# Ordering of the tensor engine's stand-in increments for the units skipped in the first and last rounds of the batch pipeline

A Trainium2 kernel in raw Bass, reviewed for correctness before it was run.

## The reference

~~~python
import numpy as np
import jax
import jax.numpy as jnp
def _softmax(x, axis=-1):
    return jax.nn.softmax(x, axis=axis)
def _gelu(x):
    return jax.nn.gelu(x, approximate=True)
def _silu(x):
    return jax.nn.silu(x)
def _sigmoid(x):
    return jax.nn.sigmoid(x)
def _layernorm(x, axis=-1, eps=1e-05):
    m = jnp.mean(x, axis=axis, keepdims=True)
    v = jnp.var(x, axis=axis, keepdims=True)
    return (x - m) / jnp.sqrt(v + eps)
def _scatter_add(tgt, idx, src, axis=0):
    return tgt.at[idx].add(src)
def _segment_sum(src, seg, n):
    return jax.ops.segment_sum(src, seg, n)
kernel_name = 'mk_prb_d2_jaxref_r8_a9221c'
def setup_inputs(seed: int=0):
    np.random.seed(seed)
    _w = jnp.asarray
    def _L0_attn_setup():
        import jax, jax.numpy as jnp
        import numpy as np
        B, S, D, H = (2, 256, 256, 16)
        HD = D // H
        SCALE = 1.0 / np.sqrt(D).astype(np.float32)
        key = jax.random.key(seed)
        k1, k2, k3 = jax.random.split(key, 3)
        x = jax.random.normal(k1, (B, S, D), dtype=jnp.float32)
        W_qkv = jax.random.normal(k2, (3 * D, D), dtype=jnp.float32) * (1.0 / np.sqrt(D))
        W_proj = jax.random.normal(k3, (D, D), dtype=jnp.float32) * (1.0 / np.sqrt(D))
        return {'x': x, 'W_qkv': W_qkv, 'W_proj': W_proj}
    _L0_attn_in = _L0_attn_setup()
    def _L0_ffn_setup():
        import jax, jax.numpy as jnp
        import numpy as np
        HIDDEN = 256
        INTER = 688
        LUT_SIZE = 16
        def _ghost_linear(x, idx, lut):
            w = lut[idx]
            return jnp.einsum('bsh,oh->bso', x, w)
        key = jax.random.key(seed)
        k_x, k_lut, k_g, k_u, k_d = jax.random.split(key, 5)
        x = jax.random.normal(k_x, (2, 512, HIDDEN), dtype=jnp.float32)
        lut = jax.random.normal(k_lut, (LUT_SIZE,), dtype=jnp.float32) * 0.02
        gate_idx = jax.random.randint(k_g, (INTER, HIDDEN), 0, LUT_SIZE, dtype=jnp.int32)
        up_idx = jax.random.randint(k_u, (INTER, HIDDEN), 0, LUT_SIZE, dtype=jnp.int32)
        down_idx = jax.random.randint(k_d, (HIDDEN, INTER), 0, LUT_SIZE, dtype=jnp.int32)
        return {'x': x, 'lut': lut, 'gate_idx': gate_idx, 'up_idx': up_idx, 'down_idx': down_idx}
    _L0_ffn_in = _L0_ffn_setup()
    def _L1_attn_setup():
        import jax, jax.numpy as jnp
        import numpy as np
        import math
        H = 256
        NH = 16
        HD = H // NH
        THETA = 10000.0
        def rotate_half(x):
            x1, x2 = (x[..., :HD // 2], x[..., HD // 2:])
            return jnp.concatenate((-x2, x1), axis=-1)
        def rope_tables(seq_len, dtype):
            inv_freq = 1.0 / THETA ** (np.arange(0, HD, 2, dtype=np.float32) / HD)
            t = np.arange(seq_len, dtype=np.float32)
            freqs = np.einsum('i,j->ij', t, inv_freq)
            emb = np.concatenate((freqs, freqs), axis=-1)
            return (jnp.asarray(np.cos(emb), dtype), jnp.asarray(np.sin(emb), dtype))
        key = jax.random.key(seed)
        ks = jax.random.split(key, 5)
        B, S = (2, 256)
        scale = 1.0 / math.sqrt(H)
        return {'hidden_states': jax.random.normal(ks[0], (B, S, H), jnp.float32), 'Wq': jax.random.normal(ks[1], (H, H), jnp.float32) * scale, 'Wk': jax.random.normal(ks[2], (H, H), jnp.float32) * scale, 'Wv': jax.random.normal(ks[3], (H, H), jnp.float32) * scale, 'Wo': jax.random.normal(ks[4], (H, H), jnp.float32) * scale}
    _L1_attn_in = _L1_attn_setup()
    def _L1_ffn_setup():
        import jax, jax.numpy as jnp
        import numpy as np
        E = 8
        K = 2
        C = 256
        I = 176
        IS = I * 2
        B, T = (2, 256)
        key = jax.random.key(seed)
        ks = jax.random.split(key, 9)
        s = 0.02
        return {'x': jax.random.normal(ks[0], (B, T, C), dtype=jnp.float32), 'gate_w': jax.random.normal(ks[1], (E, C), dtype=jnp.float32) * s, 'w1': jax.random.normal(ks[2], (E, I, C), dtype=jnp.float32) * s, 'w2': jax.random.normal(ks[3], (E, I, C), dtype=jnp.float32) * s, 'w3': jax.random.normal(ks[4], (E, C, I), dtype=jnp.float32) * s, 'sw1': jax.random.normal(ks[5], (IS, C), dtype=jnp.float32) * s, 'sw2': jax.random.normal(ks[6], (IS, C), dtype=jnp.float32) * s, 'sw3': jax.random.normal(ks[7], (C, IS), dtype=jnp.float32) * s}
    _L1_ffn_in = _L1_ffn_setup()
    _d = {'L0_attn_x': _L0_attn_in['x'], 'L0_attn_W_qkv': _L0_attn_in['W_qkv'], 'L0_attn_W_proj': _L0_attn_in['W_proj'], 'L0_ffn_lut': _L0_ffn_in['lut'], 'L0_ffn_gate_idx': _L0_ffn_in['gate_idx'], 'L0_ffn_up_idx': _L0_ffn_in['up_idx'], 'L0_ffn_down_idx': _L0_ffn_in['down_idx'], 'L1_attn_Wq': _L1_attn_in['Wq'], 'L1_attn_Wk': _L1_attn_in['Wk'], 'L1_attn_Wv': _L1_attn_in['Wv'], 'L1_attn_Wo': _L1_attn_in['Wo'], 'L1_ffn_gate_w': _L1_ffn_in['gate_w'], 'L1_ffn_w1': _L1_ffn_in['w1'], 'L1_ffn_w2': _L1_ffn_in['w2'], 'L1_ffn_w3': _L1_ffn_in['w3'], 'L1_ffn_sw1': _L1_ffn_in['sw1'], 'L1_ffn_sw2': _L1_ffn_in['sw2'], 'L1_ffn_sw3': _L1_ffn_in['sw3']}
    _x0 = _d['L0_attn_x']
    _d['L0_attn_x'] = jax.random.normal(jax.random.fold_in(jax.random.key(seed), 1), (16, 256, 256), dtype=_x0.dtype)
    del _x0
    return _d
def reference(L0_attn_x, L0_attn_W_qkv, L0_attn_W_proj, L0_ffn_lut, L0_ffn_gate_idx, L0_ffn_up_idx, L0_ffn_down_idx, L1_attn_Wq, L1_attn_Wk, L1_attn_Wv, L1_attn_Wo, L1_ffn_gate_w, L1_ffn_w1, L1_ffn_w2, L1_ffn_w3, L1_ffn_sw1, L1_ffn_sw2, L1_ffn_sw3):
    def _L0_attn_ref(x, W_qkv, W_proj):
        import jax, jax.numpy as jnp
        import numpy as np
        B, S, D, H = (2, 256, 256, 16)
        HD = D // H
        SCALE = 1.0 / np.sqrt(D).astype(np.float32)
        b, s, d = x.shape
        qkv = x @ W_qkv.T
        q, k, v = jnp.split(qkv, 3, axis=-1)
        q = q.reshape(b, s, H, HD).transpose(0, 2, 1, 3)
        k = k.reshape(b, s, H, HD).transpose(0, 2, 1, 3)
        v = v.reshape(b, s, H, HD).transpose(0, 2, 1, 3)
        attn = jnp.einsum('bhqd,bhkd->bhqk', q, k) * SCALE
        causal = jnp.tril(jnp.ones((s, s), dtype=bool))
        attn = jnp.where(causal[None, None], attn, -jnp.inf)
        probs = jax.nn.softmax(attn, axis=-1)
        out = jnp.einsum('bhqk,bhkd->bhqd', probs, v)
        out = out.transpose(0, 2, 1, 3).reshape(b, s, d)
        return out @ W_proj.T
    def _L0_ffn_ref(x, lut, gate_idx, up_idx, down_idx):
        import jax, jax.numpy as jnp
        import numpy as np
        HIDDEN = 256
        INTER = 688
        LUT_SIZE = 16
        def _ghost_linear(x, idx, lut):
            w = lut[idx]
            return jnp.einsum('bsh,oh->bso', x, w)
        gate = _ghost_linear(x, gate_idx, lut)
        up = _ghost_linear(x, up_idx, lut)
        h = jax.nn.silu(gate) * up
        return _ghost_linear(h, down_idx, lut)
    def _L1_attn_ref(hidden_states, Wq, Wk, Wv, Wo):
        import jax, jax.numpy as jnp
        import numpy as np
        import math
        H = 256
        NH = 16
        HD = H // NH
        THETA = 10000.0
        def rotate_half(x):
            x1, x2 = (x[..., :HD // 2], x[..., HD // 2:])
            return jnp.concatenate((-x2, x1), axis=-1)
        def rope_tables(seq_len, dtype):
            inv_freq = 1.0 / THETA ** (np.arange(0, HD, 2, dtype=np.float32) / HD)
            t = np.arange(seq_len, dtype=np.float32)
            freqs = np.einsum('i,j->ij', t, inv_freq)
            emb = np.concatenate((freqs, freqs), axis=-1)
            return (jnp.asarray(np.cos(emb), dtype), jnp.asarray(np.sin(emb), dtype))
        B, S, _ = hidden_states.shape
        def proj(W):
            y = jnp.einsum('bsh,oh->bso', hidden_states, W)
            return y.reshape(B, S, NH, HD).transpose(0, 2, 1, 3)
        q, k, v = (proj(Wq), proj(Wk), proj(Wv))
        cos, sin = rope_tables(S, hidden_states.dtype)
        cos, sin = (cos[None, None], sin[None, None])
        q = q * cos + rotate_half(q) * sin
        k = k * cos + rotate_half(k) * sin
        scores = jnp.einsum('bhqd,bhkd->bhqk', q, k) / math.sqrt(HD)
        causal = jnp.triu(jnp.ones((S, S), bool), k=1)
        scores = jnp.where(causal, -jnp.inf, scores)
        attn = jax.nn.softmax(scores, axis=-1)
        out = jnp.einsum('bhqk,bhkd->bhqd', attn, v)
        out = out.transpose(0, 2, 1, 3).reshape(B, S, H)
        return jnp.einsum('bsh,oh->bso', out, Wo)
    def _L1_ffn_ref(x, gate_w, w1, w2, w3, sw1, sw2, sw3):
        import jax, jax.numpy as jnp
        import numpy as np
        E = 8
        K = 2
        C = 256
        I = 176
        IS = I * 2
        B, T = (2, 256)
        Bq, Tq, Cq = x.shape
        xf = x.reshape(-1, Cq)
        logits = xf @ gate_w.T
        probs = jax.nn.softmax(logits.astype(jnp.float32), axis=-1)
        topk_p, topk_i = jax.lax.top_k(probs, K)
        comb = (jax.nn.one_hot(topk_i, E, dtype=jnp.float32) * topk_p[..., None]).sum(axis=1).astype(x.dtype)
        h1 = jnp.einsum('nc,eic->eni', xf, w1)
        h2 = jnp.einsum('nc,eic->eni', xf, w2)
        h = jax.nn.silu(h1) * h2
        eo = jnp.einsum('eni,eci->enc', h, w3)
        y = jnp.einsum('enc,ne->nc', eo, comb).reshape(Bq, Tq, Cq)
        sh = jax.nn.silu(xf @ sw1.T) * (xf @ sw2.T) @ sw3.T
        return y + sh.reshape(Bq, Tq, Cq)
    x = L0_attn_x
    xn = _layernorm(x, axis=-1)
    x = x + _L0_attn_ref(xn, L0_attn_W_qkv, L0_attn_W_proj) + _L0_ffn_ref(xn, L0_ffn_lut, L0_ffn_gate_idx, L0_ffn_up_idx, L0_ffn_down_idx)
    xn = _layernorm(x, axis=-1)
    x = x + _L1_attn_ref(xn, L1_attn_Wq, L1_attn_Wk, L1_attn_Wv, L1_attn_Wo) + _L1_ffn_ref(xn, L1_ffn_gate_w, L1_ffn_w1, L1_ffn_w2, L1_ffn_w3, L1_ffn_sw1, L1_ffn_sw2, L1_ffn_sw3)
    return x
_drawn_inputs = setup_inputs
def setup_inputs(seed=0):
    import zlib
    import numpy as np
    out = dict(_drawn_inputs(seed))
    spreads = {}
    factors = {'L1_ffn_gate_w': 8.0,
     'L1_ffn_w1': 8.0,
     'L1_ffn_w2': 8.0,
     'L1_ffn_w3': 8.0,
     'L1_ffn_sw1': 3.022,
     'L1_ffn_sw2': 2.993,
     'L1_ffn_sw3': 2.992}
    for name, (base, spread) in spreads.items():
        noise = np.random.default_rng([zlib.crc32(name.encode()), seed]).standard_normal(out[name].shape)
        drawn = base * np.exp(spread * noise) if base else spread * noise
        out[name] = jnp.asarray(drawn.astype(out[name].dtype))
    for name, factor in factors.items():
        out[name] = (out[name] * factor).astype(out[name].dtype)
    return out
~~~

## The kernel before

This version read memory that it had not written, or went out of bounds:

~~~text
RuntimeError: Attempt to read data for psum tensor paira (id: 1) accessed memory that's partially uninitialized
~~~

Parts that the change does not touch are left out, as marked.

~~~python
from contextlib import ExitStack
import numpy as np
import concourse.bass as bass
from concourse import mybir
F32 = mybir.dt.float32
F32R = mybir.dt.float32r
BF16 = mybir.dt.bfloat16
I32 = mybir.dt.int32
U32 = mybir.dt.uint32
ALU = mybir.AluOpType
ACT = mybir.ActivationFunctionType
AX = mybir.AxisListType
P = 128
B = 16
S = 256
D = 256
KT = D // P
BLK = S // P
H = 16
HD = D // H
NPAIR = H // 2
LUT = 16
INTER = 688
NE = 8
EI = 176
SI = 352
T0 = -(-INTER // P)
TS = -(-SI // P)
TE = NE * EI // P
NF = (T0, TS + TE)
SCALE = (1.0 / 16.0, 1.0 / 4.0)
EPS = 1e-5
GU_TILE = KT * 2 * P
N_GU0, N_DN0 = T0 * GU_TILE, T0 * D
N_GU1, N_DN1 = NF[1] * GU_TILE, NF[1] * D
N_QKV, N_WO, N_ROT, N_RT = KT * 3 * D, KT * D, KT * 2 * D, KT * P
N_STREAM = N_QKV + N_RT + N_GU1
STREAM_CHUNK = N_STREAM // B
LATE_CHUNK = 512
SLOT = STREAM_CHUNK
N_SLOTS = 5
LUT_PIECE = 1024
LUT_PIECES = [("A", 0, 1024), ("A", 1024, 1024), ("A", 2048, 1024), ("C", 0, 1024), ("C", 1024, 512)]
LATE = [("B", c, N_DN1 + c) for c in range(0, N_QKV, LATE_CHUNK)] \
    + [("A", c, c) for c in range(0, N_GU0, LATE_CHUNK)] + [("A", N_GU0, N_GU0)]
N_LATE_B = N_QKV // LATE_CHUNK
LATE_SLOTS = 3
N_CONST, N_CONST_SET = 6, 6
def late_for_dn(f):
    return N_LATE_B + (f * D) // LATE_CHUNK + 1
PREV = ("NM", "ST", "TR", "OT", "PROJ")
NEXT = ("LNS", "LNN")
def steps_of(kind):
    return lambda *js: [(kind, j) for j in js]
ST, STK, MAX, F = (steps_of(kind) for kind in ("ST", "STK", "MAX", "F"))
STEPS = (
# ... lines 57 to 65 left out
UNIT_KINDS = ("X", "NM", "QK", "ROT", "TR", "V", "VR", "OT", "LT", "CT", "CB0", "CB1", "CB2", "MAX")
UNITS = [[u for u in steps if (u[0] if isinstance(u, tuple) else u) in UNIT_KINDS or (u[0] == "ST" and u[1] < NPAIR)]
         for steps in STEPS]
assert all(len(u) % 2 == 0 for u in UNITS)
CREDIT = 3
# ... lines 71 to 77 left out
def build(nc, x_in, w0_lin, idx0, lut_in, w1_stream, w1_late, rope_in, ident_in, mask_in, esel_in, iota_in, y_out):
    x1 = nc.dram_tensor("x1_scratch", (B, BLK, P, D), F32, kind="Internal").ap()
    src = (x_in.rearrange("b (k p) d -> b p k d", p=P), x1.rearrange("b k p d -> b p k d"))
    dst = (x1.rearrange("b k p d -> b p k d"), y_out.rearrange("b (k p) d -> b p k d", p=P))
    with ExitStack() as ctx:
        def sb(name, shape, dt=F32):
            return ctx.enter_context(nc.sbuf_tensor(name, shape, dt))
        counters = []
        def counter(name, per, by=1):
            c = Counter(ctx.enter_context(nc.semaphore(name)), per, by)
            counters.append(c)
            return c
        def sem(name):
            return ctx.enter_context(nc.semaphore(name))
# ... lines 92 to 96 left out
        GU = (wA[:, :, 0:N_GU0].rearrange("p s (f k g c) -> p s f k g c", f=T0, k=KT, g=2),
              wD[:, :, N_QKV + N_RT:].rearrange("p s (f k g c) -> p s f k g c", f=NF[1], k=KT, g=2))
        DN = (wC[:, :, :].rearrange("p s (f c) -> p s f c", f=T0), wA[:, :, :].rearrange("p s (f c) -> p s f c", f=NF[1]))
        QKV = (wB[:, :, :].rearrange("p s (k c) -> p s k c", k=KT), wD[:, :, 0:N_QKV].rearrange("p s (k c) -> p s k c", k=KT))
        WO = (wA[:, :, N_GU0:].rearrange("p s (k c) -> p s k c", k=KT), wB[:, :, N_ROT:].rearrange("p s (k c) -> p s k c", k=KT))
        ROTW = wB[:, :, 0:N_ROT].rearrange("p s (k c) -> p s k c", k=KT)
        RTW = wD[:, :, N_QKV:N_QKV + N_RT].rearrange("p s (k c) -> p s k c", k=KT)
# ... lines 104 to 144 left out
        esum = sb("esum", [P, BLK])
        rsum = sb("rsum", [P, BLK])
        sel0 = sb("sel0", [P, BLK, NE])
        sel1 = sb("sel1", [P, BLK, NE])
        comb = sb("comb", [P, BLK, 40])
        combT = sb("combT", [40, S], F32R)
        pair = [ctx.enter_context(nc.psum_tensor(f"pair{n}", [P, 2, 512], F32)) for n in "ab"]
        pv = ctx.enter_context(nc.psum_tensor("pv", [P, 2, S], F32))
        acc = ctx.enter_context(nc.psum_tensor("acc", [P, BLK, D], F32))
        gu = [ctx.enter_context(nc.psum_tensor(f"gu{n}", [P, 2, S], F32)) for n in range(2)]
        unit_ready = counter("unit_ready", (len(UNITS[0]), len(UNITS[1])))
        pair_done = [counter(f"pair_done_{n}", (len(UNITS[0]) // 2, len(UNITS[1]) // 2)) for n in "ab"]
        ln_stats = counter("ln_stats", (4, 4))
        ln_rstd = counter("ln_rstd", (2, 2))
        xn_done = counter("xn_done", (1, 1))
        x_hi = counter("x_hi", (1, 1))
        qk_hi = counter("qk_hi", (1, 1))
        qk_lo = counter("qk_lo", (0, 1))
        rope_sum = counter("rope_sum", (0, 1))
        stk_loaded = [counter(f"stk_loaded{n}", (6, 6), 16) for n in range(4)]
        nm_loaded = counter("nm_loaded", (2, 2), 16)
        masked = counter("masked", (8, 8))
        pv_done = counter("pv_done", (8, 8))
        pv_out = counter("pv_out", (4, 4))
        den_done = counter("den_done", (1, 1))
        o_hi = counter("o_hi", (1, 1))
        gu_ready = counter("gu_ready", NF)
        tanh_done = counter("tanh_done", NF)
        gate_done = counter("gate_done", NF)
        hid_done = counter("hid_done", NF)
        weighted = counter("weighted", (0, TE))
        h_hi = counter("h_hi", NF)
        h_lo = counter("h_lo", NF)
        dn_done = counter("dn_done", NF)
        acc_ready = counter("acc_ready", (1, 1))
        y_done = counter("y_done", (1, 1))
        top_step = counter("top_step", (0, 11))
        exps_done = counter("exps_done", (0, 2))
        comb_done = counter("comb_done", (0, 4))
        comb_hi = counter("comb_hi", (0, 1))
        MADE_BY = {
            "PE": (unit_ready, pv_done, gu_ready, dn_done, acc_ready),
            "ACT": (x_hi, qk_hi, o_hi, tanh_done, h_hi, exps_done, comb_hi),
            "DVE": (pair_done[0], pair_done[1], ln_stats, xn_done, qk_lo, pv_out, den_done, gate_done, hid_done,
                    h_lo, y_done, top_step, comb_done),
            "POOL": (ln_rstd, rope_sum, masked, weighted),
            "SP": (*stk_loaded, nm_loaded),
        }
        assert sorted(id(c) for v in MADE_BY.values() for c in v) == sorted(id(c) for c in counters)
        x_loaded = [sem(f"x_loaded{n}") for n in range(2)]
        y_stored = [sem(f"y_stored{n}") for n in range(2)]
        raw_loaded = [sem(f"raw_loaded{n}") for n in range(2)]
        raw_hi, raw_lo = sem("raw_hi"), sem("raw_lo")
        late_loaded = [sem(f"late_loaded{n}") for n in range(LATE_SLOTS)]
        late_hi, late_lo = sem("late_hi"), sem("late_lo")
        const_loaded, const_hi, const_set = sem("const_loaded"), sem("const_hi"), sem("const_set")
        w0_loaded, w0_hi, w0_lo = sem("w0_loaded"), sem("w0_hi"), sem("w0_lo")
        idx_loaded = [sem(f"idx_loaded{n}") for n in range(2)]
        lut_step = sem("lut_step")
        dve_passed, pool_passed, sp_passed = sem("dve_passed"), sem("pool_passed"), sem("sp_passed")
        def prime(eng, who):
            for c in MADE_BY[who]:
                eng.sem_inc(c.handle, CREDIT * c.by)
        def wait(eng, c, layer, b, k):
            eng.wait_ge(c.handle, c.at(layer, b, k))
        def alone(eng, passed):
            eng.sem_inc(passed, 1)
        def unit(layer, what):
            j = UNITS[layer].index(what)
            return j, j % 2, j // 2
        def unit_filled(eng, rnd, what):
            wait(eng, unit_ready, *rnd, unit(rnd[0], what)[0] + 1)
        def unit_read(eng, rnd, what):
            _, p, turn = unit(rnd[0], what)
            wait(eng, pair_done[p], *rnd, turn + 1)
        def banks_free(eng, rnd, what):
            _, p, turn = unit(rnd[0], what)
            wait(eng, pair_done[p], *rnd, turn)
        def banks(rnd, what):
            return pair[unit(rnd[0], what)[1]]
        def read_out(rnd, what):
            return pair_done[unit(rnd[0], what)[1]].handle
        def stored_two_before(layer, b, n):
            return (b - n) * (16 // 2) + 16 * (1 + layer * (B // 2))
        def loaded_by(layer, b, n):
            return (b - n) * (16 // 2) + 16 * (1 + layer * (B // 2))
        def walk(eng, step, left_out=None):
            def go(rnd, prev, own, nxt):
                for s in STEPS[rnd[0]]:
                    kind, j = s if isinstance(s, tuple) else (s, None)
                    batch = prev if kind in PREV else nxt if kind in NEXT else own
                    if batch is not None:
                        step(rnd, s, kind, j, batch)
                    elif left_out is not None and s in UNITS[rnd[0]]:
                        left_out(rnd, s)
            for layer in range(2):
                go((layer, 0), (0, B - 1, 1) if layer else None, (layer, 0, 0), (layer, 1, 1))
                with eng.Fori(0, B // 2 - 1) as i:
                    for n in (1, 0):
                        b = i * 2 + (2 - n)
                        go((layer, b), (layer, b - 1, 1 - n), (layer, b, n), (layer, b + 1, 1 - n))
                go((layer, B - 1), (layer, B - 2, 0), (layer, B - 1, 1), None if layer else (1, 0, 0))
            go((1, B), (1, B - 1, 1), None, None)
        def last_of_layer0(layer, b):
            return layer == 0 and isinstance(b, int) and b == B - 1
        def dram_batch(view, b):
            return view[bass.ds(b, 1)].rearrange("a p k d -> (a p) k d")
        def flat(t, n, dt=None):
            dims = " ".join("abcde"[:len(t.shape) - 1])
            v = t[tuple(slice(None) for _ in t.shape)]
            v = v.rearrange(f"p {dims} -> p ({dims})") if len(t.shape) > 2 else v
            v = v[:, 0:n]
            return v.bitcast(dt) if dt is not None else v
        def store(w):
            return {"A": wA, "B": wB, "C": wC}[w]
        def late_slot(c):
            s = 2 + c % LATE_SLOTS
            return big[:, s * SLOT:s * SLOT + LATE_CHUNK]
        def idx_slot(c, n):
            return flat(split, 2048, I32)[:, (c % 2) * LUT_PIECE:(c % 2) * LUT_PIECE + n]
        block = ctx.enter_context(nc.Block())
        @block.sync
        def _(sp):
            prime(sp, "SP")
            for n in range(2):
                sp.sem_inc(y_stored[n], 16)
            sp.dma_start(xt[:, 0, :, :], dram_batch(src[0], 0)).then_inc(x_loaded[0], 16)
            sp.dma_start(lut[:, :], lut_in.partition_broadcast(P)).then_inc(const_loaded, 16)
            sp.dma_start(ident[:, :], ident_in).then_inc(const_loaded, 16)
            sp.dma_start(th[:, 0, :], mask_in).then_inc(const_loaded, 16)
            sp.dma_start(rope[:, :, :], rope_in).then_inc(const_loaded, 16)
            sp.dma_start(iota[:, :], iota_in).then_inc(const_loaded, 16)
            sp.dma_start(flat(prob, TE * P)[0:64], esel_in).then_inc(const_loaded, 16)
            for c, (_, _, n) in enumerate(LUT_PIECES):
                if c >= 2:
                    sp.wait_ge(lut_step, 2 * LUT * (c - 1))
                sp.dma_start(idx_slot(c, n), idx0[:, c * LUT_PIECE:c * LUT_PIECE + n]).then_inc(idx_loaded[c % 2], 16)
                if c == 1:
                    sp.dma_start(big[:, 0:N_QKV], w0_lin[:, 0:N_QKV]).then_inc(w0_loaded, 16)
                    sp.dma_start(big[:, N_QKV:N_QKV + N_WO], w0_lin[:, N_QKV:]).then_inc(w0_loaded, 16)
            sp.wait_ge(w0_lo, 2 + len(LUT_PIECES))
            def stack_rows(jj):
                for r in range(2):
                    p0 = 32 * jj + 16 * r
                    for c, parts in enumerate((slice(1, 3), slice(0, 3, 2), slice(1, 4, 2))):
                        q0 = 64 * r + 16 * c
                        sp.dma_start(stkf[q0:q0 + 16, :, 2 * jj:2 * jj + 2, :], split[p0:p0 + 16, parts, :, :])\
                            .then_inc(stk_loaded[jj].handle, 16)
            def load_x(layer, b, n):
                sp.wait_ge(y_stored[n], stored_two_before(layer, b, n))
                alone(sp, sp_passed)
                sp.dma_start(xt[:, n, :, :], dram_batch(src[layer], b)).then_inc(x_loaded[n], 16)
            def step(rnd, s, kind, j, batch):
                layer, b, n = batch
                if kind == "NM":
                    unit_read(sp, rnd, s)
                    for r in range(2):
                        sp.dma_start(stkf[64 * r + 48:64 * r + 49, 0, :, :], nmT[8 * r:8 * r + 8, :])\
                            .then_inc(nm_loaded.handle, 16)
                elif kind == "STK":
                    if j == 0:
                        if layer == 0:
                            unit_read(sp, rnd, "QK")
                        else:
                            wait(sp, qk_lo, layer, b, 1)
                        alone(sp, sp_passed)
                    unit_filled(sp, rnd, ("ST", 2 * j + 1))
                    stack_rows(j)
                elif kind == "RAW":
                    sp.wait_ge(raw_lo, b + 1)
                    alone(sp, sp_passed)
                    sp.dma_start(big[:, n * SLOT:n * SLOT + STREAM_CHUNK],
                                 w1_stream[:, bass.ds(b * STREAM_CHUNK, STREAM_CHUNK)])\
                        .then_inc(raw_loaded[n], 16)
                    if last_of_layer0(layer, b):
                        for c in range(LATE_SLOTS):
                            sp.dma_start(late_slot(c), w1_late[:, LATE[c][2]:LATE[c][2] + LATE_CHUNK])\
                                .then_inc(late_loaded[c % LATE_SLOTS], 16)
                elif kind == "LATE" and last_of_layer0(layer, b):
                    for c in range(LATE_SLOTS, len(LATE)):
                        sp.wait_ge(late_lo, c - LATE_SLOTS + 1)
                        sp.dma_start(late_slot(c), w1_late[:, LATE[c][2]:LATE[c][2] + LATE_CHUNK])\
                            .then_inc(late_loaded[c % LATE_SLOTS], 16)
                elif kind == "PROJ":
                    wait(sp, y_done, layer, b, 1)
                    alone(sp, sp_passed)
                    sp.dma_start(dram_batch(dst[layer], b), xt[:, n, :, :]).then_inc(y_stored[n], 16)
                elif kind == "LNS":
                    load_x(layer, b, n)
            walk(sp, step)
            for n in range(2):
                sp.wait_ge(y_stored[n], 16 * (1 + B))
        @block.tensor
        def _(pe):
            prime(pe, "PE")
            def three(out, lhs, rhs, start, stop=False, **more):
                pe.matmul(out, lhs(0), rhs(0), start=start, stop=False, **more)
                pe.matmul(out, lhs(0), rhs(1), start=False, stop=False, **more)
                return pe.matmul(out, lhs(1), rhs(0), start=False, stop=stop, **more)
            def left_out(rnd, s):
                banks_free(pe, rnd, s)
                pe.sem_inc(unit_ready.handle, 1)
                pe.sem_inc(read_out(rnd, s), 1)
            pe.wait_ge(const_loaded, 16 * N_CONST)
            pe.wait_ge(const_set, N_CONST_SET)
            pe.wait_ge(const_hi, 1)
            pe.wait_ge(w0_lo, 2 + len(LUT_PIECES))
            def step(rnd, s, kind, j, batch):
                layer, b, n = batch
                if kind in ("QK", "ROT"):
                    banks_free(pe, rnd, s)
                    if kind == "QK":
                        unit_read(pe, rnd, "X")
                        if layer == 1:
                            pe.wait_ge(raw_lo, 2 + B)
                    else:
                        pe.wait_ge(late_lo, N_LATE_B)
                    w = QKV[layer] if kind == "QK" else ROTW
                    for qk in range(2):
                        for t in range(2):
                            for kt in range(KT):
                                mm = three(banks(rnd, s)[:, qk, t * S:(t + 1) * S],
                                           lambda h: w[:, h, kt, (2 * qk + t) * P:(2 * qk + t + 1) * P],
                                           lambda h: xT[:, h, kt, :], start=kt == 0, stop=kt == KT - 1)
                    mm.then_inc(unit_ready.handle, 1)
                elif kind in ("V", "VR"):
                    banks_free(pe, rnd, s)
                    for blk in range(BLK):
                        for kt in range(KT):
                            mm = three(banks(rnd, s)[:, 0, blk * D:(blk + 1) * D],
                                       lambda h: xT[:, h, kt, blk * P:(blk + 1) * P],
                                       lambda h: QKV[layer][:, h, kt, 2 * D:3 * D], start=kt == 0, stop=kt == KT - 1)
                    if kind == "VR":
                        for kt in range(KT):
                            mm = three(banks(rnd, s)[:, 1, 0:S], lambda h: RTW[:, h, kt, :],
                                       lambda h: xT[:, h, kt, :], start=kt == 0, stop=kt == KT - 1)
                    mm.then_inc(unit_ready.handle, 1)
                elif kind == "LT":
                    banks_free(pe, rnd, s)
                    unit_read(pe, rnd, "VR")
                    for blk in range(BLK):
                        mm = pe.matmul(banks(rnd, s)[:, 0, blk * NE:(blk + 1) * NE], nmT[0:NE, blk * P:(blk + 1) * P],
                                       ident[0:NE, 0:NE], start=True, stop=True)
                    mm.then_inc(unit_ready.handle, 1)
                elif kind == "CT":
                    banks_free(pe, rnd, s)
                    wait(pe, comb_done, layer, b, 4)
                    for blk in range(BLK):
                        mm = pe.matmul(banks(rnd, s)[0:40, 0, blk * P:(blk + 1) * P], comb[:, blk, :], ident[:, :],
                                       start=True, stop=True)
                    mm.then_inc(unit_ready.handle, 1)
                elif kind in ("CB0", "CB1", "CB2"):
                    banks_free(pe, rnd, s)
                    unit_read(pe, rnd, "CT")
                    c = int(kind[2])
                    for x, t in enumerate(range(4 * c, min(4 * c + 4, TE))):
                        mm = pe.matmul(banks(rnd, s)[:, x // 2, (x % 2) * S:(x % 2 + 1) * S], esel[0:40, t, :],
                                       combT[:, :], start=True, stop=True)
                    mm.then_inc(unit_ready.handle, 1)
                elif kind == "MAX":
                    banks_free(pe, rnd, s)
                    if j % 2 == 0:
                        wait(pe, stk_loaded[j // 2], layer, b, 6)
                    for blk in range(BLK):
                        for r in range(2):
                            rows = slice(64 * r, 64 * r + 48)
                            pe.matmul(banks(rnd, s)[:, r, blk * S:(blk + 1) * S],
                                      stk[rows, 0, j, blk * P:(blk + 1) * P], stk[rows, 1, j, :],
                                      start=blk == 0, stop=False, skip_group_check=True)
                    for r in range(2):
                        diag = banks(rnd, s)[:, r, :].rearrange("p (a c) -> p a c", c=P)[:, 0:4:3, :]
                        mm = pe.matmul(diag, identb[:, :], maskb[:, :, :], start=False, stop=True,
                                       skip_group_check=True)
                    mm.then_inc(unit_ready.handle, 1)
                elif kind == "NM":
                    banks_free(pe, rnd, s)
                    unit_read(pe, (layer, b), ("MAX", NPAIR - 1))
                    for blk in range(BLK):
                        mm = pe.matmul(banks(rnd, s)[0:H, 0, blk * P:(blk + 1) * P], mx[:, blk, :], ident[:, :],
                                       start=True, stop=True)
                    mm.then_inc(unit_ready.handle, 1)
                elif kind == "ST":
                    if j < NPAIR:
                        banks_free(pe, rnd, s)
                        if j == 0:
                            wait(pe, nm_loaded, layer, b, 2)
                        for kb in range(BLK):
                            for r in range(2):
                                rows = slice(64 * r, 64 * r + 49)
                                mm = pe.matmul(banks(rnd, s)[:, r, kb * S:(kb + 1) * S],
                                               stk[rows, 1, j, kb * P:(kb + 1) * P], stk[rows, 0, j, :],
                                               start=True, stop=True)
                        mm.then_inc(unit_ready.handle, 1)
                    if j >= 1:
                        u = j - 1
                        wait(pe, masked, layer, b, u + 1)
                        if u % 2 == 0:
                            wait(pe, pv_out, layer, b, u // 2)
                        for r in range(2):
                            h = 2 * u + r
                            rows = slice(32 * (h % 4), 32 * (h % 4) + 32)
                            pe.matmul(pv[rows, 0, :].rearrange("p (a c) -> p a c", a=2), vaug[:, 0, h, :],
                                      prob[:, u % 2, 0:3:2, r, :],
                                      start=True, stop=False, skip_group_check=True)
                            mm = pe.matmul(pv[rows, 0, P:S], vaug[:, 1, h, :], prob[:, u % 2, 1, r, :],
                                           start=False, stop=True, skip_group_check=True)
                        mm.then_inc(pv_done.handle, 1)
                elif kind == "TR":
                    banks_free(pe, rnd, s)
                    wait(pe, pv_out, layer, b, 4)
                    for blk in range(BLK):
                        for g in range(4):
                            mm = pe.transpose(banks(rnd, s)[:, blk, g * P:(g + 1) * P],
                                              pvT[:, g, blk * P:(blk + 1) * P], ident[:, :])
                    mm.then_inc(unit_ready.handle, 1)
                elif kind == "OT":
                    banks_free(pe, rnd, s)
                    unit_read(pe, rnd, "TR")
                    for kt in range(KT):
                        for blk in range(BLK):
                            mm = pe.transpose(banks(rnd, s)[:, 0, kt * S + blk * P:kt * S + (blk + 1) * P],
                                              o_tok[:, blk, kt * P:(kt + 1) * P], ident[:, :])
                    mm.then_inc(unit_ready.handle, 1)
                elif kind == "X":
                    wait(pe, xn_done, layer, b, 1)
                    banks_free(pe, rnd, s)
                    for kt in range(KT):
                        for blk in range(BLK):
                            mm = pe.transpose(banks(rnd, s)[:, 0, kt * S + blk * P:kt * S + (blk + 1) * P],
                                              xn[:, blk, kt * P:(kt + 1) * P], ident[:, :])
                    mm.then_inc(unit_ready.handle, 1)
                elif kind == "PROJ":
                    unit_read(pe, rnd, "OT")
                    for blk in range(BLK):
                        for kt in range(KT):
                            mm = three(acc[:, blk, :], lambda h: oT[:, h, kt, blk * P:(blk + 1) * P],
                                       lambda h: WO[layer][:, h, kt, :], start=False, skip_group_check=True,
                                       stop=blk == BLK - 1 and kt == KT - 1)
                    mm.then_inc(acc_ready.handle, 1)
                elif kind == "F":
                    if j < NF[layer]:
                        wait(pe, hid_done, layer, b, j - 1)
                        for g in range(2):
                            for kt in range(KT):
                                mm = three(gu[j % 2][:, g, :], lambda h: GU[layer][:, h, j, kt, g, :],
                                           lambda h: xT[:, h, kt, :], start=kt == 0, stop=kt == KT - 1)
                        mm.then_inc(gu_ready.handle, 1)
                    if j >= 2:
                        f = j - 2
                        wait(pe, h_lo, layer, b, f + 1)
                        if f == 0:
                            wait(pe, y_done, layer, b, 0)
                        if layer == 1:
                            pe.wait_ge(late_lo, late_for_dn(f))
                        for blk in range(BLK):
                            mm = three(acc[:, blk, :], lambda h: hs[:, f % 2, h, blk * P:(blk + 1) * P],
                                       lambda h: DN[layer][:, h, f, :], start=f == 0 and blk == 0,
                                       skip_group_check=True)
                        mm.then_inc(dn_done.handle, 1)
            walk(pe, step, left_out)
        @block.scalar
        def _(act):
            prime(act, "ACT")
            act.wait_ge(const_loaded, 16 * N_CONST)
            act.copy(esel[:, :, :].rearrange("p a b -> p (a b)"), flat(prob, TE * P)[0:64]).then_inc(const_hi, 1)
            act.wait_ge(w0_loaded, 32)
            act.copy(wB[:, 0, :], big[:, 0:N_QKV]).then_inc(w0_hi, 1)
            act.copy(wA[:, 0, N_GU0:], big[:, N_QKV:N_QKV + N_WO]).then_inc(w0_hi, 1)
            for c, (w, at, n) in enumerate(LUT_PIECES):
                act.wait_ge(lut_step, 2 * LUT * (c + 1))
                act.copy(store(w)[:, 0, at:at + n], flat(pvT, n)).then_inc(w0_hi, 1)
            def late(c0, c1):
                for c in range(c0, c1):
                    w, at, _ = LATE[c]
                    act.wait_ge(late_loaded[c % LATE_SLOTS], 16 * (c // LATE_SLOTS + 1))
                    act.copy(store(w)[:, 0, at:at + LATE_CHUNK], late_slot(c)).then_inc(late_hi, 1)
            def step(rnd, s, kind, j, batch):
                layer, b, n = batch
                if kind == "QK" and layer == 0:
                    unit_filled(act, rnd, s)
                    act.copy(split[:, 1:3, :, :].rearrange("p a b c -> p a (b c)").bitcast(F32R),
                             banks(rnd, s)[:, :, :]).then_inc(qk_hi.handle, 1)
                elif kind == "ROT":
                    wait(act, rope_sum, layer, b, 1)
                    act.copy(split[:, 1:3, :, :].rearrange("p a b c -> p (a b c)").bitcast(F32R),
                             ropet.rearrange("p a s -> p (a s)")).then_inc(qk_hi.handle, 1)
                elif kind in ("V", "VR"):
                    unit_filled(act, rnd, s)
                    v = act.copy(vaug[:, :, :, 0:HD],
                                 banks(rnd, s)[:, 0, :].rearrange("p (k h d) -> p k h d", k=BLK, h=H))
                    if kind == "V":
                        v.then_inc(read_out(rnd, s), 1)
                    else:
                        act.copy(lgT, banks(rnd, s)[0:NE, 1, 0:S]).then_inc(read_out(rnd, s), 1)
                elif kind == "LT":
                    wait(act, top_step, layer, b, 5)
                    for blk in range(BLK):
                        act.activation(ex[:, blk, :], lg[:, blk, :], ACT.Exp, bias=nmax[:, blk:blk + 1],
                                       accum_out=esum[:, blk:blk + 1]).then_inc(exps_done.handle, 1)
                elif kind == "CT":
                    unit_filled(act, rnd, s)
# ... lines 546 to 814 left out
def layout(a):
# ... lines 816 to 853 left out
    return {
# ... lines 855 to 857 left out
        "iota_in": np.tile(np.arange(NE, dtype=f), (P, 1)),
    }
def kernel(**inputs):
# ... lines 861 to 864 left out
    args = {n: nc.dram_tensor(n, v.shape, mybir.dt.from_np(v.dtype), kind="ExternalInput").ap()
            for n, v in arrays.items()}
    y = nc.dram_tensor("y_out", (B, S, D), F32, kind="ExternalOutput").ap()
# ... lines 868 to 871 left out
~~~

## The change

The kernel runs two transformer layers over 16 batches as a software pipeline. In round (0,0) there is no previous batch, and in round (1,16) there is no own batch, so the tensor engine skips those units but still advances `unit_ready` and `pair_done` to keep all counts aligned. The change makes the engine wait until every earlier unit of the round has signalled completion before it adds such a stand-in count. A reader of an earlier unit can then be released only by that unit's own matmul.

~~~diff
--- before.py
+++ after.py
@@ -341,8 +341,9 @@
                 pe.matmul(out, lhs(0), rhs(0), start=start, stop=False, **more)
                 pe.matmul(out, lhs(0), rhs(1), start=False, stop=False, **more)
                 return pe.matmul(out, lhs(1), rhs(0), start=False, stop=stop, **more)
             def left_out(rnd, s):
+                wait(pe, unit_ready, *rnd, unit(rnd[0], s)[0])
                 banks_free(pe, rnd, s)
                 pe.sem_inc(unit_ready.handle, 1)
                 pe.sem_inc(read_out(rnd, s), 1)
             pe.wait_ge(const_loaded, 16 * N_CONST)
~~~

## The check

The check is the build for the chip, then a run in the instruction-level simulator with its race detector on. The run must end, and the outputs must be finite and agree with the reference within bounds. The ways it can end:

A. it passes
B. a data race: two accesses to the same memory (SBUF, PSUM or DRAM) that nothing orders, a PSUM bank conflict among them
C. a semaphore race: a wait that different increments can meet, or an increment or clear that is not ordered with a wait and can change what the wait sees
D. deadlock or hang: instructions wait on each other for ever, whether the build finds the cycle, the simulator stops, or the run times out
E. NaN or inf turns up in an output or on the way
F. wrong values: finite, but they differ from the reference by more than the check allows
G. a read of memory that was never written or still holds another tile's data, or an access out of bounds
H. the build refuses the kernel: no space, an operand or instruction that the hardware rules do not allow, or a check of the builder such as low-precision accumulation
I. the chip stops the program with an error

## The review, before the run

**The earlier failure.** `unit_ready` is raised in two ways. Real units use `mm.then_inc(unit_ready.handle, 1)`, which fires when the matmul completes. Skipped units use `pe.sem_inc(unit_ready.handle, 1)`, which no matmul carries.

The Trainium skill's PSUM page says the sequencer waits only for dispatch of earlier instructions, so a standalone increment can overtake matmuls in flight. Adjacent units use opposite pairs (`j % 2`). The old `banks_free` in `left_out` therefore waited on the other pair and not on unit j-1. With unit j-1 real and unit j skipped, the stand-in raised `unit_ready` to the value that reader j-1 awaits while its matmuls were still writing. In round 0 this gives exactly a partially unwritten `paira`.

**The new wait, in numbers.** `unit(rnd[0], s)[0]` is j, and a reader of unit i waits for `i + 1`. Waiting for j means that units 0..j-1 have all signalled. The stand-in then moves the count from j to j+1, which releases only waiters on the skipped unit itself. There is no off-by-one: j+1 would block for ever, and j-1 would leave the hole open.

At j = 0 of round (0,0) the value should be the primed credit of 3, which PE adds itself in `prime(pe, "PE")`. `Counter.at` is not shown. At round (1,16) it should be the total through round (1,15).

**Can the wait hang?** Everything it waits for is earlier in PE's own stream. `UNITS` is filtered from `STEPS` in order, and `walk` visits the same order. Every kind in `UNIT_KINDS` ends with one `unit_ready` increment in its PE branch, and the `ST` branch makes one only for `j < NPAIR`, matching the filter. Two skips in a row are met by the first one's `sem_inc`. No other engine is involved, so no new cycle appears.

**Loop trips.** All three batches are set in every other round, including those inside `Fori`, so `left_out` runs only in rounds (0,0) and (1,16). The new wait never takes a register value. Round 0 skips NM, eight ST, TR and OT. The last round skips the own-batch kinds.

**`pair_done`.** DVE, ACT and PE all raise it. PE raises it only after `banks_free`, so the read of the previous turn on that pair is already counted. The next reader's increment follows `unit_filled`, which follows PE's fill. The increments form one chain. DVE's priming is covered because turn 0 also waits for the credit.

**SP on skipped units.** `unit_filled(sp, rnd, ("ST", 2 * j + 1))` in round 0 is met by the stand-in. There is no earlier `stk` reader to protect there. Safe.

**PSUM coverage.** QK, MAX, ST and TR fill both banks. X and V fill bank 0. VR also writes columns 0:256 of bank 1, which `lgT` reads. CB2 fills three of four quarters (TE = 11), so its reader must stop at three, and that reader is not shown.

**Accumulation.** MAX starts only at `blk == 0`. Block 1 finds its bits clear and overwrites, then the diagonal mask adds. `pv` starts per 32-partition quadrant over all 256 columns. Safe.

**Streams.** `raw_lo` fits two buffers if it starts at 2 (`b + 1`, and `2 + B` at layer 1). Late pieces number 10, and `late_for_dn(13)` is 10. `y_stored` for layer 1, b = 0 is 144, the primed 16 plus eight stores. Safe.

**Build rules.** Consecutive waits on PE already occur elsewhere, for example `wait(pe, xn_done, layer, b, 1)` before `banks_free`. No operand, shape or space changes. Numerics are untouched.

**Least trusted place.** The DVE, Pool and most ACT steps are not shown, and neither is `STEPS`. The earlier run probably stopped in the first round, so later hand-overs may not have been exercised by it: reuse of `split`, `prob` and `pvT` after set-up, the late weight pieces, and round (1,16). A race there would be independent of this change.

Chances: A 0.62, B 0.11, C 0.06, D 0.05, E 0.02, F 0.06, G 0.06, H 0.01, I 0.01.

Forecast: A

## The result

The version passed the check.

## Why

**What decides.** The two versions differ by one line, `wait(pe, unit_ready, *rnd, unit(rnd[0], s)[0])` in `left_out`. Without it the run stopped on a read of `paira` that was "partially uninitialized". With it the check passed, so the failing read depended on that line.

**Why the old order failed.** A real unit raises `unit_ready` from its last matmul, `mm.then_inc(unit_ready.handle, 1)`. A skipped unit raises it by `pe.sem_inc(unit_ready.handle, 1)`, which no matmul carries. The Trainium skill's page "PSUM — Partial Sum Buffer" says the sequencer waits only for earlier instructions to be dispatched, not to complete.

Number the units of a round from 0 and leave out the base value. The reader of unit i waits for i + 1. Let unit j-1 be real and unit j skipped:

- `banks_free` for unit j waits on the pair that unit j shares with unit j-2. It therefore shows the earlier units of that pair, up to j-2, read or stood in for; a reader of unit j-2 waits for `unit_ready` at j-1.
- Nothing there covers unit j-1, which uses the other pair.
- The stand-in then raises the count to j while the matmuls of unit j-1 may still be writing, and j is the value that unit's reader awaits.

`left_out` needs a batch of `None` and a step in `UNITS`. That happens in rounds (0,0) and (1,B) only. A read of words never written points to round (0,0), since by (1,B) the pairs have been filled many times.

**Why the new order holds.** Waiting for j means units 0 to j-1 have signalled. The stand-in then moves the count from j to j+1 and can release only waiters on the skipped unit.

**Slips that would break it (not run).**
- Waiting for j+1 would make PE wait for the increment it is about to make, and it would hang.
- Waiting for j-1 would leave the hole open, because units 0 to j-2 can meet it while unit j-1 is still writing.
- Placing the wait after the `sem_inc` would let the stand-in help to meet it, and the early release would remain.

**Why it adds no deadlock.** All that the wait needs lies earlier in PE's own stream: matmuls already issued, or an earlier stand-in. `UNITS` is filtered from `STEPS` in order, and `walk` goes through `STEPS` in the same order. Each unit branch raises `unit_ready` once (the `ST` branch does so before its `pv` matmuls, and for `j < NPAIR`). SP's `unit_filled(sp, rnd, ("ST", 2 * j + 1))` is met in round (0,0) by the stand-in. Full rounds impose the same unit order on that wait.

**`pair_done`.** DVE, ACT and PE all raise it. PE's `pe.sem_inc(read_out(rnd, s), 1)` comes after `banks_free`, so the previous turn on that pair has been counted. A later reader's increment follows PE's later fill. The race detector passed these counts.

**PSUM contents.** MAX uses `start=blk == 0`, so block 1 finds its bits clear and overwrites before the diagonal mask adds. `VR` fills columns 0:256 of its second bank, and `lgT` reads `[0:NE, 1, 0:S]`, the same range.

**Not settled.** The step order and most reading steps lie in parts left out, so the unit whose reader ran early cannot be named. `Counter.at` is left out too, so the base value is inferred from `CREDIT` and the priming loop. The pass covers the remaining hand-overs but does not explain each one.

## On a chip

No chip run is shown. The PSUM skill page says a matmul's own increment fires on completion, so the repaired order should carry over, but the simulator's pass does not show how the other hand-overs of this hand-synchronised kernel behave under the chip's timing.

## The review in hindsight

The review was right. The step that decided it was working out which pair `banks_free` covers, "therefore waited on the other pair and not on unit j-1", and then checking the new value: "Waiting for j means that units 0..j-1 have all signalled." It tried both neighbours of j and closed the deadlock question by noting that everything waited for lies earlier in PE's own stream.

One statement is wrong: "All three batches are set in every other round". Round (1,B-1) is called with `None if layer else (1, 0, 0)`, so its next batch is `None`. The conclusion survives for another reason. The kinds that use the next batch are `NEXT = ("LNS", "LNN")`, and neither is in `UNIT_KINDS`, so `left_out` is not called for them. The second half of the test in `walk`, `s in UNITS[rnd[0]]`, is the line to cite.

The review kept 0.38 away from A and named the parts left out as its least trusted place, which was fair.

## What to carry to other kernels

When one semaphore is raised both by engine instructions on completion and by standalone sequencer increments, check each standalone increment against the earlier instructions that raise the same semaphore and may still be in flight: it can land first and meet the wait meant for one of them. In a pipeline with two alternating buffers, a wait on the skipped step's own buffer says nothing of the step before, which uses the other. Check that the stand-in is added after the count has reached its base value plus the number of earlier steps, and try the values one above and one below on paper.
